# A change to a kernel

A Trainium2 kernel in raw Bass. Each change is traced through the code before it is run; then its result is given, and at the end why.

## The inputs

From the reference program:

~~~python
kernel_name = 'mk_metaformer_d2_conv_nhwc768_r4_6e9143'
~~~

The reference program's inputs, by name, type and shape:

~~~text
x: float32 [8, 16, 16, 192]
L0_conv_w_qkv: float32 [576, 192]
L0_conv_b_qkv: float32 [576]
L0_conv_w_proj: float32 [192, 192]
L0_conv_b_proj: float32 [192]
L0_ffn_Wg: float32 [32, 192]
L0_ffn_e_bias: float32 [32]
L0_ffn_W_gate_up: float32 [32, 192, 928]
L0_ffn_W_down: float32 [32, 464, 192]
L0_ffn_Wsg: float32 [192, 928]
L0_ffn_Wsu: float32 [192, 928]
L0_ffn_Wsd: float32 [928, 192]
L1_conv_Wq: float32 [192, 192]
L1_conv_bq: float32 [192]
L1_conv_Wk: float32 [192, 192]
L1_conv_bk: float32 [192]
L1_conv_Wv: float32 [192, 192]
L1_conv_bv: float32 [192]
L1_conv_Wo: float32 [192, 192]
L1_conv_bo: float32 [192]
L1_ffn_norm1_w: float32 [192]
L1_ffn_w_qkv: float32 [192, 288]
L1_ffn_w_out: float32 [192, 192]
L1_ffn_norm2_w: float32 [192]
L1_ffn_w_router: float32 [192, 16]
L1_ffn_w_gate_up: float32 [16, 192, 768]
L1_ffn_w_down: float32 [16, 384, 192]
~~~

## The kernel

This version passes the check below. Parts that the changes do not touch are left out, as marked.

~~~python
from contextlib import ExitStack
import numpy as np
import concourse.bass as bass
from concourse import mybir
P = 128
B, IMG, C = 8, 16, 192
NT = B * IMG * IMG // P
TOK = NT * P
NH, HD = 12, 16
WIN = 7
KC, KP = 2, C // 2
E0, I0, IS0, TOP0, CAP = 32, 464, 928, 6, 48
SLOT = 64
NPAIR = E0 // 2
DC0 = 4
DP0 = I0 // DC0
SC = IS0 // DP0
E1, FF, NKV = 16, 384, 3
REP = NH // NKV
DC1 = FF // P
NSORT = 2 * TOK // P + E1
KW0 = 11 * IMG
BIG = 3.0e38
NEG = -1.0e30
RING = 2
# ... lines 26 to 29 left out
ALU = mybir.AluOpType
ACT = mybir.ActivationFunctionType
AX = mybir.AxisListType.X
CF = {}
CB = {}
def _lay(table, items):
    at = 0
    for name, n in items:
        table[name] = (at, n)
        at += n
    return at
NCF = _lay(CF, [("ident", P), ("iota_slot", CAP), ("iota_tok", P), ("cos", 2 * HD), ("sin", 2 * HD),
                ("pick", E0), ("tiles", 16), ("sorted", NSORT), ("half", 2), ("neg", 10)])
NCB = _lay(CB, [("identb", P), ("tri", P), ("ones", P), ("mask_n", 4 * KW0), ("mask_w", 512),
                ("mask_c0", 512), ("mask_c1", 512), ("tokinfo", 6)])
def constants():
# ... lines 46 to 48 left out
    def put(arr, table, name, val):
        at, n = table[name]
        arr[:, at:at + n] = np.asarray(val, np.float32).reshape(P, n) if np.ndim(val) > 1 else val
# ... lines 52 to 76 left out
    put(b, CB, "mask_w", np.tile(w, (1, 4)))
    c0 = np.where(p[:, None] >= p[None], 0.0, NEG)
    put(b, CB, "mask_c0", np.tile(c0, (1, 4)))
    k2 = np.arange(2 * P)
    put(b, CB, "mask_c1", np.tile(np.where(P + p[:, None] >= k2[None], 0.0, NEG), (1, 2)))
# ... lines 82 to 85 left out
    def __init__(self, name, kinds, dve_links):
        self.name = name
        self.groups = []
        self.last_of_tile = {}
        for t, width, k0, kw, pieces, mask in kinds:
            for h0 in range(0, NH, width):
                self.groups.append((t, list(range(h0, h0 + width)), k0, kw, pieces, mask))
            self.last_of_tile[t] = len(self.groups) - 1
        self.n = len(self.groups)
        self.by_dve = (self.n + 1) // 2
        self.by_act = self.n // 2
NEIGH = Attention("n", [(0, 2, 0, KW0, [(0, P, 0), (P, KW0 - P, 1)], ("mask_n", 0)),
                        (1, 2, 2 * P - KW0, KW0, [(0, KW0 - P, 2), (KW0 - P, P, 1)], ("mask_n", 2 * KW0))], 0)
WINDOW = Attention("w", [(0, 4, 0, P, [(0, P, 0)], ("mask_w", 0)),
                         (1, 4, P, P, [(0, P, 1)], ("mask_w", 0))], 0)
CAUSAL = Attention("c", [(0, 4, 0, P, [(0, P, 0)], ("mask_c0", 0)),
                         (1, 2, 0, 2 * P, [(0, P, 0), (P, P, 1)], ("mask_c1", 0))], 0)
LINKS = {"A": 32, "B": 10, "C": 58}
UPTO = "G"
def build(nc, d, out):
    ctx = ExitStack()
    with ctx:
        def sb(name, shape, dt=F32):
            return ctx.enter_context(nc.sbuf_tensor(name, shape, dt))
        def sem(name):
            return ctx.enter_context(nc.semaphore(name))
        cf = sb("cf", [P, NCF])
        cb = sb("cb", [P, NCB], BF16)
        def cst(name):
            at, n = CF[name]
            return cf[:, at:at + n]
        def cstb(name, off=0, n=None):
            at, m = CB[name]
            return cb[:, at + off:at + off + (n if n is not None else m - off)]
# ... lines 120 to 138 left out
        R = sb("R", [P, E1 * (GU1 + DN1)])
# ... lines 140 to 142 left out
        def carve(words, at_end):
            if at_end:
                high[0] -= words
                start = high[0]
            else:
                start = low[0]
                low[0] += words
            assert low[0] <= high[0], (low, high)
            return R[:, start:start + words]
# ... lines 152 to 156 left out
        xn = carve(2 * C, True).rearrange("p (t c) -> p t c", t=2)
# ... lines 158 to 188 left out
        tokinfo = sb("tokinfo", [P, 2, 3], BF16)
# ... lines 190 to 217 left out
        BK = [ctx.enter_context(nc.psum_tensor(f"bank{j}", [P, 512], F32)) for j in range(8)]
        S0, S1, T0, T1, O0, O1, M0, M1 = BK
        SCORE, PT, OB = [S0, S1, M0, M1], [T0, T1], [O0, O1]
        GATE = [T0, T1, O0, O1, S0, S1]
        def gate_act(c):
            return probs[0:DP0, (c % 6) // 2, (c % 2) * 256:(c % 2) * 256 + 256]
        rows0 = nc.dram_tensor("rows0", [TOK, C + E0], F32)
        sorted_x = nc.dram_tensor("sorted_x", [NSORT * P, C], F32)
        sorted_y = nc.dram_tensor("sorted_y", [NSORT * P, C], F32)
        rows0_t = rows0[:, :].rearrange("(i t p) c -> i p t c", t=2, p=P)
        S = {}
        def s(name):
            if name not in S:
                S[name] = sem(name)
            return S[name]
        def per_image(a, name):
            return {"scores": a.n, "max": a.n, "exp": a.n, "pt": a.n, "pv": a.n, "pta": a.by_act, "ptd": a.by_dve,
                    "read": 2, "norm": 2, "qkT": 4 if a is CAUSAL else 6, "qkTa": 3,
                    "qkTd": 1 if a is CAUSAL else 3, "qkv": 2 if a is CAUSAL else 3,
                    "v": 0 if a is CAUSAL else 1}.get(name, 1)
        def psem(name):
            return s(f"att_{name}")
        def count(a, name, i, k):
            if a is NEIGH:
                return i * per_image(a, name) + k
            turn = per_image(WINDOW, name) + per_image(CAUSAL, name)
            before = B * per_image(NEIGH, name) + (per_image(WINDOW, name) if a is CAUSAL else 0)
            return i * turn + (before + k)
        def await_(eng, a, name, i, k):
            eng.wait_ge(psem(name), count(a, name, i, k))
# ... lines 248 to 264 left out
        def settle():
            nc.vector.memset(scratch[:, 0:1], 0.0)
        class Links:
            def __init__(self, eng, sm, i, per):
                self.eng, self.sm, self.base, self.k, self.per = eng, sm, i * per, 0, per
            def inc(self, ins):
                self.k += 1
                ins.then_inc(self.sm, 1)
            def __call__(self, ins):
                self.inc(ins)
                self.eng.wait_ge(self.sm, self.base + self.k)
            def end(self):
                assert self.k == self.per, (self.sm, self.k)
        def qk_rows(a, t):
            nk = NKV if a is CAUSAL else NH
            return t * NH, 2 * NH + t * nk, nk
        def q_ap(h, t):
            return qkT[:, h, t * P:(t + 1) * P]
        def k_ap(a, h, k0, kw):
            return qkT[:, NH + (h // REP if a is CAUSAL else h), k0:k0 + kw]
        def v_ap(a, h, n, vt):
            return v_sb[0:n, vt, h // REP if a is CAUSAL else h, :]
        def head_groups(a):
            q = [(False, h, 4, (S0, S1)[n % 2]) for n, h in enumerate(range(0, NH, 4))]
            k = [(True, NH, NKV, T0)] if a is CAUSAL else \
                [(True, NH + h, 4, (T0, T1)[n % 2]) for n, h in enumerate(range(0, NH, 4))]
            order = []
            while q or k:
                order += q[:1] + k[:1]
                q, k = q[1:], k[1:]
            return order
        def split_qk(a, i, link):
            nq, nk = 2 * NH, 2 * qk_rows(a, 0)[2]
            f = qk[:, 0:nq + nk, :]
            def part(side, at, n=1, step=1):
                r0, rows = ((0, nq), (nq, nk), (0, nq + nk))[side]
                return qk_parts[:, r0:r0 + rows, at:at + (n - 1) * step + 1:step, :]
            def one(side, at):
                return part(side, at).rearrange("p r s e -> p r (s e)")
            await_(nc.vector, a, "read", i, 2)
            link(nc.vector.tensor_copy(one(2, 0), f))
            link(nc.vector.tensor_tensor(f, f, one(2, 0), ALU.subtract))
            link(nc.vector.tensor_copy(one(2, 1), f))
            link.inc(nc.vector.tensor_tensor(one(0, 5), f[:, 0:nq], one(0, 1), ALU.subtract))
            link(nc.vector.tensor_tensor(one(1, 4), f[:, nq:nq + nk], one(1, 1), ALU.subtract))
            nc.vector.tensor_copy(part(0, 2, 2), part(0, 0, 2))
            nc.vector.tensor_copy(part(0, 4, 2, 2), part(0, 0, 2))
            nc.vector.tensor_copy(one(0, 7), one(0, 5))
            nc.vector.tensor_copy(part(1, 3, 2, 2), part(1, 0).to_broadcast([P, nk, 2, HD]))
            nc.vector.tensor_copy(part(1, 2, 2, 5), part(1, 1).to_broadcast([P, nk, 2, HD]))
            nc.vector.tensor_copy(one(1, 6), one(1, 4)).then_inc(psem("parts"), 1)
        def transpose_qk(pe, a, i):
            await_(pe, a, "parts", i, 1)
            done = {False: 0, True: 0}
            for is_k, h0, heads, bank in head_groups(a):
                if done[is_k] >= 2:
                    await_(pe, a, "qkTd" if is_k else "qkTa", i, done[is_k] - 1)
                done[is_k] += 1
                for h in range(heads):
                    for t in range(2):
                        q0, k0, _ = qk_rows(a, t)
                        row = k0 + h0 - NH + h if is_k else q0 + h0 + h
                        ins = nc.tensor.transpose(bank[:, :].bitcast(BF16)[:, (h * 2 + t) * P:(h * 2 + t + 1) * P],
                                                  qk_parts[:, row, :, :].rearrange("p s e -> p (s e)"), cstb("identb"))
                ins.then_inc(psem("qkT"), 1)
        def attention_pe(pe, a, i):
            await_(pe, a, "qkTa", i, per_image(a, "qkTa"))
            await_(pe, a, "qkTd", i, per_image(a, "qkTd"))
            def scores(u):
                t, heads, k0, kw, _, (mname, moff) = a.groups[u]
                if u >= 4:
                    await_(pe, a, "exp", i, u - 3)
                if u == 2 and a is NEIGH:
                    pe.wait_ge(s("a_done"), i + 1)
                bank = SCORE[u % 4]
# ... lines 340 to 345 left out
            def transposes(u):
                t, heads, k0, kw, pieces, _ = a.groups[u]
                await_(pe, a, "exp", i, u + 1)
                if u >= 2:
                    if u % 2 == 0:
                        await_(pe, a, "ptd", i, u // 2)
                    else:
                        await_(pe, a, "pta", i, u // 2)
                for c, (c0, n, _) in sorted(enumerate(pieces), key=lambda e: -e[1][1]):
# ... lines 355 to 359 left out
            def pv(u):
# ... lines 361 to 363 left out
                if u % 2 == 0:
                    await_(pe, a, "ptd", i, u // 2 + 1)
                else:
                    await_(pe, a, "pta", i, u // 2 + 1)
                for g, h in enumerate(heads):
                    for c, (c0, n, vt) in enumerate(pieces):
                        col = (c * len(heads) + g) * P
                        ins = nc.tensor.matmul(OB[t][:, h * (HD + 1):(h + 1) * (HD + 1)],
                                               probsT[0:n, u % 2, col:col + P], v_ap(a, h, n, vt),
                                               start=(c == 0), stop=(c == len(pieces) - 1))
                ins.then_inc(psem("pv"), 1)
            for u in range(a.n + 3):
                if u < a.n:
                    scores(u)
                if 2 <= u < a.n + 2:
                    transposes(u - 2)
                if u >= 3:
                    pv(u - 3)
            for t in range(2):
                await_(pe, a, "norm", i, t + 1)
                for k in range(KC):
                    ins = nc.tensor.transpose(M0[0:KP, k * 256 + t * P:k * 256 + (t + 1) * P],
                                              o_sb[:, t, :].rearrange("p (f k) -> p k f", k=KC)[:, k, :], ident)
            ins.then_inc(psem("oT"), 1)
        def project(pe, a, w, i):
            await_(pe, a, "oTc", i, 1)
            for t in range(2):
                for k in range(KC):
                    ins = nc.tensor.matmul(M1[:, t * C:(t + 1) * C], xnT[:, k, t * P:(t + 1) * P], w[:, k, :],
                                           start=(k == 0), stop=(k == KC - 1))
            ins.then_inc(psem("proj"), 1)
        def attention_dve(dve, a, i, link):
            def copy_pt(u):
                _, heads, _, _, pieces, _ = a.groups[u]
                await_(dve, a, "pt", i, u + 1)
                if u >= 2:
                    await_(dve, a, "pv", i, u - 1)
                w = len(heads) * P
                for c, (_, n, _) in enumerate(pieces):
                    ins = nc.vector.tensor_copy(probsT[0:n, u % 2, c * w:(c + 1) * w], PT[u % 2][0:n, c * w:(c + 1) * w])
                ins.then_inc(psem("ptd"), 1)
            def normalise(t):
                await_(dve, a, "pv", i, a.last_of_tile[t] + 1)
                ov = OB[t][:, 0:NH * (HD + 1)].rearrange("p (h e) -> p h e", e=HD + 1)
                link(nc.vector.reciprocal(rden[:, t, :], ov[:, :, HD]))
                nc.vector.tensor_tensor(o_sb[:, t, :].rearrange("p (h e) -> p h e", e=HD), ov[:, :, 0:HD],
                                        rden[:, t, :].unsqueeze(2).to_broadcast([P, NH, HD]), ALU.mult)\
                    .then_inc(psem("norm"), 1)
            for u in range(a.n + 4):
                if u < a.n:
                    _, heads, _, kw, _, _ = a.groups[u]
                    await_(dve, a, "scores", i, u + 1)
                    g = len(heads)
                    nc.vector.tensor_reduce(neg_max[:, u % 4, 0:g],
                                            SCORE[u % 4][:, 0:g * kw].rearrange("p (g k) -> p g k", g=g),
                                            AX, ALU.max, negate=True).then_inc(psem("max"), 1)
                if 2 <= u < a.n + 2 and u % 2 == 0:
                    copy_pt(u - 2)
                for t in range(2):
                    if u - 4 == a.last_of_tile[t]:
                        normalise(t)
        def attention_act(act, a, i):
            for u in range(a.n + 2):
                if u < a.n:
                    _, heads, _, kw, _, _ = a.groups[u]
                    await_(act, a, "max", i, u + 1)
                    if u >= 3:
                        await_(act, a, "pt", i, u - 2)
                    for g in range(len(heads)):
                        ins = nc.scalar.activation(probs[:, u % 3, g * kw:(g + 1) * kw],
                                                   SCORE[u % 4][:, g * kw:(g + 1) * kw], ACT.Exp,
                                                   bias=neg_max[:, u % 4, g:g + 1])
                    ins.then_inc(psem("exp"), 1)
                if u >= 2 and u % 2 == 1:
                    v = u - 2
                    _, heads, _, _, pieces, _ = a.groups[v]
                    await_(act, a, "pt", i, v + 1)
                    if v >= 2:
                        await_(act, a, "pv", i, v - 1)
                    w = len(heads) * P
                    for c, (_, n, _) in enumerate(pieces):
                        ins = nc.scalar.activation(probsT[0:n, v % 2, c * w:(c + 1) * w], PT[v % 2][0:n, c * w:(c + 1) * w],
                                                   ACT.Copy)
                    ins.then_inc(psem("pta"), 1)
            await_(act, a, "oT", i, 1)
            nc.scalar.activation(xnT[:, :, :], M0[0:KP, :].rearrange("p (k t) -> p k t", k=KC), ACT.Copy)\
                .then_inc(psem("oTc"), 1)
        def qk_copies_act(act, a, i):
            for n, (is_k, h0, heads, bank) in enumerate(head_groups(a)):
                if not is_k:
                    await_(act, a, "qkT", i, n + 1)
                    nc.scalar.activation(qkT[:, h0:h0 + heads, :].rearrange("p h t -> p (h t)"),
                                         bank[:, :].bitcast(BF16)[:, 0:heads * 256], ACT.Copy,
                                         scale=float(HD) ** -0.5).then_inc(psem("qkTa"), 1)
        def qk_copies_dve(dve, a, i):
            for n, (is_k, h0, heads, bank) in enumerate(head_groups(a)):
                if is_k:
                    await_(dve, a, "qkT", i, n + 1)
                    nc.vector.tensor_copy(qkT[:, h0:h0 + heads, :].rearrange("p h t -> p (h t)"),
                                          bank[:, :].bitcast(BF16)[:, 0:heads * 256]).then_inc(psem("qkTd"), 1)
        def transpose_pair(pe, src):
            for t in range(2):
                for k in range(KC):
                    ins = nc.tensor.transpose(M0[0:KP, k * 256 + t * P:k * 256 + (t + 1) * P],
                                              src[:, t, 0:C].rearrange("p (f k) -> p k f", k=KC)[:, k, :], ident)
            return ins
        def copy_pair(dst):
            return nc.scalar.activation(dst[:, :, :], M0[0:KP, :].rearrange("p (k t) -> p k t", k=KC), ACT.Copy)
        def conv_qkv_pe(pe, a, w, i):
            for t, bank in ((0, S0), (1, S1)):
# ... lines 474 to 477 left out
            for t in range(2):
                for k in range(KC):
                    ins = nc.tensor.matmul(OB[t][:, 0:C], xnT[:, k, t * P:(t + 1) * P], w[:, k, 2 * C:3 * C],
                                           start=(k == 0), stop=(k == KC - 1))
            if a is NEIGH:
                n = KW0 - P
                for k in range(KC):
# ... lines 485 to 487 left out
        def conv_qkv_dve(dve, a, brow, i):
            for t, bank in ((0, S0), (1, S1)):
                await_(dve, a, "qkv", i, t + 1)
                nc.vector.tensor_tensor(qk.rearrange("p (s t h) e -> p s t (h e)", s=2, t=2)[:, :, t, :],
                                        bank[:, 0:2 * C].rearrange("p (s n) -> p s n", s=2),
                                        brow[:, 0:2 * C].rearrange("p (s n) -> p s n", s=2), ALU.add)\
                    .then_inc(psem("read"), 1)
            await_(dve, a, "qkv", i, 3)
            parts = [(P, 0, O0[:, 0:C]), (P, 1, O1[:, 0:C])]
            if a is NEIGH:
                parts.append((KW0 - P, 2, O0[0:KW0 - P, C:2 * C]))
            for n, vt, src in parts:
                ins = nc.vector.tensor_tensor(v_sb[0:n, vt, :, 0:HD], src.rearrange("p (h e) -> p h e", e=HD),
                                              brow[0:n, 2 * C:3 * C].rearrange("p (h e) -> p h e", e=HD), ALU.add)
            ins.then_inc(psem("v"), 1)
        def turns(eng, n, body):
            with eng.Fori(0, n - 1) as i:
                body(i, True)
            body(n - 1, False)
        def tile_x(i, t):
            return x_all[:, bass.ds(2 * i + t, 1), :].rearrange("p a c -> p (a c)")
        def image_x(i):
            return x_all[:, bass.ds(2 * i, 2), :]
        def two(psum_cols):
            return psum_cols.rearrange("p (t c) -> p t c", t=2)
        def ln_stats(link, i, ready):
            settle()
            for t in range(2):
                (link if t else link.inc)(nc.vector.bn_stats(stats[:, t, :], tile_x(i, t)))
            settle()
            for t in range(2):
                ins = nc.vector.bn_aggr(mean_var[:, t, :], stats[:, t, :])
            ins.then_inc(ready, 1)
        def ln_apply(dst, i):
            for t in range(2):
                ins = nc.vector.tensor_scalar(dst[:, t, 0:C], tile_x(i, t), mean_var[:, t, 0:1], rstd[:, t:t + 1],
                                              ALU.subtract, ALU.mult)
            return ins
        EARLY = high[0] // GU1
# ... lines 527 to 534 left out
        def chunked(w):
            return w.rearrange("(p k) n -> p k n", k=KC)
        @block.sync
        def _(sp):
# ... lines 539 to 541 left out
            for dst, src in ((wqkv, chunked(d["L0_conv_w_qkv"])), (wproj, chunked(d["L0_conv_w_proj"])),
                             (brow, d["brow0"]), (wg0, chunked(d["L0_ffn_Wg"])), (ebias, d["ebias"]),
                             (wsg, chunked(d["L0_ffn_Wsg"])), (wsu, chunked(d["L0_ffn_Wsu"])),
                             (wsd, d["L0_ffn_Wsd"].rearrange("(c p) n -> p c n", p=DP0))):
                sp.dma_start(dst[:, :] if len(dst.shape) == 2 else dst[:, :, :], src).then_inc(s("wa_loaded"), 16)
            def load_pair(jj, r):
                sp.dma_start(ring_gu[r].rearrange("p h k f -> p h (k f)"), gu0_d[r][jj]).then_inc(s(f"ring{r}"), 16)
                sp.dma_start(ring_dn[r].rearrange("p h c f -> p h (c f)"), dn0_d[r][jj]).then_inc(s(f"ring{r}"), 16)
# ... lines 550 to 559 left out
            for dst, src in ((wqkv, chunked(d["L1_conv_w"])), (wproj, chunked(d["L1_conv_Wo"])), (brow, d["brow1"])):
                sp.dma_start(dst[:, :] if len(dst.shape) == 2 else dst[:, :, :], src).then_inc(s("wc_loaded"), 16)
            with sp.Fori(1, NPAIR // 2) as jj:
                for r in range(2):
# ... lines 564 to 585 left out
        def _(pool):
            def root(link, src, scale, eps):
                link(nc.gpsimd.tensor_tensor(rstd[:, :], src, cst("neg")[:, scale:scale + 2], ALU.mult))
                link(nc.gpsimd.tensor_tensor(rstd[:, :], rstd[:, :], cst("neg")[:, eps:eps + 2], ALU.add))
                return nc.gpsimd.tensor_tensor(rstd[:, :], rstd[:, :], cst("neg")[:, 0:2], ALU.pow)
            pool.wait_ge(s("const_loaded"), 32)
            link = Links(pool, s("a_pool"), 0, 0)
            def a_root(link, k, eps):
                pool.wait_ge(s("a_var"), k)
                root(link, mean_var[:, :, 1], ONE, eps).then_inc(s("a_rstd"), 1)
            a_root(link, 1, EPS6)
            def a_body(i, more):
                link = Links(pool, s("a_pool"), i, 4)
                link.base = link.base + 2
                if more:
                    a_root(link, 2 * i + 2, EPS6)
                    a_root(link, 2 * i + 3, EPS5)
                else:
                    a_root(link, 2 * i + 2, EPS5)
# ... lines 605 to 621 left out
            def c_root(link, name, k, src, scale, eps):
                pool.wait_ge(s(name), k)
                root(link, src, scale, eps).then_inc(s("c_rstd"), 1)
            mv, ss = mean_var[:, :, 1], sumsq[:, :]
            c_root(Links(pool, s("c_pool"), 0, 0), "c_var", 1, mv, ONE, EPS6)
            def c_body(i, more):
                link = Links(pool, s("c_pool"), i, 8)
                link.base = link.base + 2
                c_root(link, "c_var", 2 * i + 2, mv, ONE, EPS5)
                c_root(link, "c_ss", 2 * i + 1, ss, PER_C, EPS6)
                if more:
                    c_root(link, "c_var", 2 * i + 3, mv, ONE, EPS6)
                c_root(link, "c_ss", 2 * i + 2, ss, PER_C, EPS6)
                pool.wait_ge(s("c_mr"), i + 1)
                nc.gpsimd.tensor_copy(m_all[:, bass.ds(2 * i, 2), :], row0[:, :, 0:C]).then_inc(s("c_m"), 1)
            turns(pool, B, c_body)
            if UPTO == "G":
# ... lines 639 to 641 left out
                for n in range(NT):
                    for k in range(2):
                        pool.indirect_dma_start(out=sorted_x[:, :],
                                                out_offset=bass.IndirectOffsetOnAxis(slots_i[:, k, n:n + 1], 0),
                                                in_=m_all[:, n, :], in_offset=None).then_inc(s("scattered"), 16)
                pool.wait_ge(s("scattered"), 16 * 2 * NT)
                with pool.Fori(0, NSORT // 2) as n:
# ... lines 649 to 663 left out
        def _(act):
            act.wait_ge(s("const_loaded"), 32)
            act.wait_ge(s("wa_loaded"), 16 * 8)
            def a_head(i, k):
                act.wait_ge(s("a_xT"), k)
                copy_pair(xnT).then_inc(s("a_xTc"), 1)
            a_head(0, 1)
            qk_copies_act(act, NEIGH, 0)
            def a_body(i, more):
                attention_act(act, NEIGH, i)
                if more:
                    a_head(i + 1, i + 2)
                act.wait_ge(s("a_tT"), i + 1)
                copy_pair(xnT).then_inc(s("a_tTc"), 1)
                act.wait_ge(s("a_logits"), i + 1)
                nc.scalar.activation(expl[:, :, :], two(M1[:, 0:2 * E0]), ACT.Exp, scale=-1.0).then_inc(s("a_expl"), 1)
                for c in range(SC):
                    act.wait_ge(s("a_gu"), SC * i + c + 1)
                    if c >= 6:
                        act.wait_ge(s("a_h"), SC * i + c - 5)
                    nc.scalar.activation(gate_act(c), GATE[c % 6][0:DP0, 0:256], ACT.Silu).then_inc(s("a_silu"), 1)
                if more:
                    qk_copies_act(act, NEIGH, i + 1)
            turns(act, B, a_body)
            def b_rows(jj):
                act.wait_ge(s("b_xT"), jj + 1)
                nc.scalar.activation(xsT[:, :, :, :], M0[0:KP, :].rearrange("p (r k t) -> p r k t", r=2, k=KC),
                                     ACT.Copy).then_inc(s("b_xTc"), 1)
            b_rows(0)
            def b_body(jj, more):
                for r in range(2):
                    act.wait_ge(s(f"b_gu{r}"), jj + 1)
                    nc.scalar.activation(h_sb[:, r, :], (S0, O0)[r][:, 0:I0], ACT.Silu).then_inc(s(f"b_silu{r}"), 1)
                act.wait_ge(s("b_hT0"), jj + 1)
                nc.scalar.activation(hTs[0:DP0, 0, :], PT[0][0:DP0, :], ACT.Copy).then_inc(s("b_hTc0"), 1)
                if more:
                    b_rows(jj + 1)
            turns(act, NPAIR // 2, b_body)
            def c_copy(k):
                act.wait_ge(s("c_xT"), k)
                copy_pair(xnT).then_inc(s("c_xTc"), 1)
            c_copy(1)
            qk_copies_act(act, WINDOW, 0)
            def c_body(i, more):
                attention_act(act, WINDOW, i)
                def squares(n):
                    act.wait_ge(s("c_u"), 2 * i + n + 1)
                    for t in range(2):
                        ins = nc.scalar.activation(tmp[:, t, :], u_sb[:, t, :], ACT.Square, accum_out=sumsq[:, t:t + 1])
                    ins.then_inc(s("c_ss"), 1)
# ... lines 714 to 719 left out
                squares(1)
                c_copy(3 * i + (4 if more else 3))
                act.wait_ge(s("c_negmax"), i + 1)
                for t in range(2):
# ... lines 724 to 729 left out
            if UPTO == "G":
                def f_rows(n):
                    act.wait_ge(s("f_xT"), n + 2)
                    nc.scalar.activation(xsT[:, :, :, :], M0[0:KP, :].rearrange("p (r k t) -> p r k t", r=2, k=KC),
                                         ACT.Copy).then_inc(s("f_xTc"), 1)
                f_rows(0)
                def f_body(n, more):
                    for r in range(2):
                        act.wait_ge(s(f"f_gu{r}"), n + 1)
                        nc.scalar.activation(h_sb[:, r, 0:FF], (S0, O0)[r][:, 0:FF], ACT.Silu)\
                            .then_inc(s(f"f_silu{r}"), 1)
                    act.wait_ge(s("f_hT0"), n + 1)
                    nc.scalar.activation(hTs[:, 0, 0:FF], PT[0][:, 0:FF], ACT.Copy).then_inc(s("f_hTc0"), 1)
                    if more:
                        f_rows(n + 1)
                turns(act, NSORT // 2, f_body)
        @block.vector
        def _(dve):
            dve.wait_ge(s("const_loaded"), 32)
            nc.vector.memset(v_sb[:, :, :, :], 1.0)
            nc.vector.memset(choice[:, :, :, :], BIG)
            nc.vector.memset(before0[:, :], 0.0)
            nc.vector.memset(before_all[:, 0, :], 0.0)
            nc.vector.memset(ids_acc[:, :, :], 0.0)
            nc.vector.tensor_copy(cb[:, :], y0_words[:, 0:NCB])
            nc.vector.tensor_copy(tokinfo[:, :, :], y0_words[:, CB["tokinfo"][0]:NCB].rearrange("p (t n) -> p t n", t=2))
            nc.vector.memset(cmp2[:, :, :], 0.0).then_inc(s("set"), 1)
            dve.wait_ge(s("set"), 1)
            nc.vector.memset(onehot[0][:, :, :], 0.0)
            nc.vector.memset(onehot[1][:, :, :], 0.0)
            ahead = [("a_done", 1), ("c_m", 1), ("row_stored", 16), ("b_yc", 1), ("f_xT", 1), ("f_yc", 1), ("f_stored", 16)]
            for n, (name, by) in enumerate(ahead):
                nc.vector.memset(scratch[:, n + 1:n + 2], 0.0).then_inc(s(name), by)
            dve.wait_ge(s("set"), 1)
            dve.wait_ge(s("x_loaded"), 16)
            dve.wait_ge(s("wa_loaded"), 16 * 8)
            def a_norm(link, i, k):
                ln_stats(link, i, s("a_var"))
                dve.wait_ge(s("a_rstd"), k)
                ln_apply(xn, i).then_inc(s("a_xn"), 1)
            link = Links(dve, s("a_link"), 0, 7)
            a_norm(link, 0, 1)
            conv_qkv_dve(dve, NEIGH, brow, 0)
            split_qk(NEIGH, 0, link)
            link.end()
            qk_copies_dve(dve, NEIGH, 0)
            def a_body(i, more):
                link = Links(dve, s("a_link"), i, LINKS["A"])
                link.base = link.base + 7
                if more:
                    a_norm(link, i + 1, 2 * i + 2)
                attention_dve(dve, NEIGH, i, link)
                await_(dve, NEIGH, "proj", i, 1)
                link(nc.vector.tensor_tensor(tmp[:, :, :], two(M1[:, 0:2 * C]),
                                             brow[:, 3 * C:4 * C].unsqueeze(1).to_broadcast([P, 2, C]), ALU.add))
                link(nc.vector.tensor_tensor(image_x(i), image_x(i), tmp[:, :, :], ALU.add))
                ln_stats(link, i, s("a_var"))
                if more:
                    conv_qkv_dve(dve, NEIGH, brow, i + 1)
                dve.wait_ge(s("a_rstd"), 2 * i + (3 if more else 2))
                dve.wait_ge(s("row_stored"), 16 * i + 16)
                ln_apply(row0, i).then_inc(s("a_tn"), 1)
                if more:
                    split_qk(NEIGH, i + 1, link)
                dve.wait_ge(s("a_expl"), i + 1)
                link(nc.vector.tensor_scalar(sig[:, :, :], expl[:, :, :], 1.0, None, ALU.add))
                link(nc.vector.reciprocal(sig[:, :, :], sig[:, :, :]))
                link(nc.vector.tensor_tensor(choice[:, :, 0, 0:E0], sig[:, :, :],
                                             ebias[:, :].unsqueeze(1).to_broadcast([P, 2, E0]), ALU.add))
                n = E0 + 8 - TOP0
                settle()
                for t in range(2):
                    (link if t else link.inc)(nc.vector.max(top8[:, t, 0, :], choice[:, t, 0, 0:n]))
                settle()
                for t in range(2):
                    (link if t else link.inc)(nc.vector.match_replace(left[:, t, 0, 0:n], top8[:, t, 0, :], choice[:, t, 0, 0:n], NEG))
                link(nc.vector.tensor_scalar(mask[:, :, :], left[:, :, 0, 0:E0], NEG / 2, None, ALU.is_le))
                nc.vector.tensor_copy(mask_b[:, :, :], mask[:, :, :]).then_inc(s("a_mask"), 1)
                link(nc.vector.tensor_tensor(expl[:, :, :], sig[:, :, :], mask[:, :, :], ALU.mult))
                link(nc.vector.tensor_reduce(wsum[:, :, 0], expl[:, :, :], AX, ALU.add))
                link(nc.vector.tensor_scalar(wsum[:, :, 0], wsum[:, :, 0], 1e-20, None, ALU.add))
                link(nc.vector.reciprocal(wsum[:, :, 1], wsum[:, :, 0]))
                for t in range(2):
                    ins = nc.vector.tensor_scalar(row0[:, t, C:C + E0], expl[:, t, :], wsum[:, t, 1:2], 2.5,
                                                  ALU.mult, ALU.mult)
                ins.then_inc(s("a_row"), 1)
                for c in range(SC):
                    dve.wait_ge(s("a_silu"), SC * i + c + 1)
                    nc.vector.tensor_tensor(hT[:, c, :], gate_act(c), GATE[c % 6][0:DP0, 256:512], ALU.mult).then_inc(s("a_h"), 1)
                if more:
                    qk_copies_dve(dve, NEIGH, i + 1)
                link(nc.vector.tensor_scalar(sig[:, :, :], mask[:, :, :], -4096.0, 4096.0, ALU.mult, ALU.add))
                dve.wait_ge(s("a_pos"), i + 1)
                link(nc.vector.tensor_tensor(pos[:, :, :], two(M1[:, 0:2 * E0]), sig[:, :, :], ALU.add))
                for t in range(2):
                    ins = nc.vector.tensor_tensor(onehot[t][:, :, 0:CAP],
                                                  cst("iota_slot").unsqueeze(1).to_broadcast([P, E0, CAP]),
                                                  pos[:, t, :].unsqueeze(2).to_broadcast([P, E0, CAP]), ALU.is_equal)
                ins.then_inc(s("a_onehot"), 1)
                for t in range(2):
                    link(nc.vector.tensor_tensor(before0[:, :], before0[:, :], mask_b[:, t, :], ALU.add))
                dve.wait_ge(s("a_ids"), i + 1)
                link(nc.vector.tensor_tensor(ids_acc[:, :, :], ids_acc[:, :, :],
                                             M1[:, 64:64 + 3 * NPAIR].rearrange("p (j n) -> p j n", n=3), ALU.add))
                link(nc.vector.tensor_scalar(tokinfo[:, :, 0], tokinfo[:, :, 0], 2.0, None, ALU.add))
                dve.wait_ge(s("a_shared"), i + 1)
                link(nc.vector.tensor_tensor(image_x(i), image_x(i), two(M0[:, 0:2 * C]), ALU.add))
                nc.vector.memset(scratch[:, 15:16], 0.0).then_inc(s("a_done"), 1)
                if more:
                    link.end()
            turns(dve, B, a_body)
            nc.vector.scalar_tensor_tensor(ids_f[:, :], ids_acc[:, :, 0], float(P), ids_acc[:, :, 1], ALU.mult, ALU.add)\
                .then_inc(s("b_link"), 1)
            dve.wait_ge(s("b_link"), 1)
            nc.vector.tensor_copy(ids_rel[:, :], ids_f[:, :])
            nc.vector.tensor_copy(ids_i[:, :], ids_f[:, :]).then_inc(s("b_idf"), 1)
            def slot_weights(link, jj):
                for r in range(2):
                    dve.wait_ge(s(f"xs{r}"), 16 * jj + 16)
                    link(nc.vector.tensor_tensor(wslot[:, r, 0:2], xs[:, r, bass.ds(4 * jj + 2 * r + C, 2)], cst("half"),
                                                 ALU.mult))
                    link(nc.vector.tensor_tensor(wsl[:, r, 0:1], wslot[:, r, 0:1], wslot[:, r, 1:2], ALU.add))
                    nc.vector.tensor_tensor(wsl[:, r, 1:2], wsl[:, r, 0:1],
                                            ids_acc[:, bass.ds(2 * jj + r, 1), 2], ALU.mult).then_inc(s(f"b_wslot{r}"), 1)
            def b_body(jj, more):
                link = Links(dve, s("b_done"), jj, LINKS["B"])
                slot_weights(link, jj)
                for r in range(2):
                    dve.wait_ge(s(f"b_silu{r}"), jj + 1)
                    nc.vector.tensor_tensor(h_sb[:, r, :], h_sb[:, r, :], (S1, O1)[r][:, 0:I0], ALU.mult)\
                        .then_inc(s(f"b_h{r}"), 1)
                dve.wait_ge(s("b_hT1"), jj + 1)
                nc.vector.tensor_copy(hTs[0:DP0, 1, :], PT[1][0:DP0, :]).then_inc(s("b_hTc1"), 1)
                dve.wait_ge(s("b_y"), jj + 1)
                for r in range(2):
                    dve.wait_ge(s(f"b_wslot{r}"), jj + 1)
                    link(nc.vector.tensor_scalar(y_f[:, r, :], M1[:, r * C:(r + 1) * C], wsl[:, r, 1:2], None, ALU.mult))
                def part(k):
                    return y0_all[:, bass.ds(2 * jj, 2), k, :]
# ... lines 869 to 877 left out
            def c_onehot(link, i):
                for t in range(2):
                    for j in range(NPAIR):
                        ins = nc.vector.tensor_scalar(comb_s[:, t, j, :], cst("iota_tok"), ids_rel[:, j:j + 1], None,
                                                      ALU.is_equal)
                    ins.then_inc(s("c_onehot"), 1)
                    dve.wait_ge(s("c_onehot"), 2 * i + t + 1)
                    link(nc.vector.tensor_scalar(ids_rel[:, :], ids_rel[:, :], float(-P), None, ALU.add))
            def c_combine(link, i):
                dve.wait_ge(s("c_comb"), i + 1)
                link(nc.vector.tensor_tensor(image_x(i), image_x(i), two(T0[:, 0:2 * C]), ALU.add))
                ln_stats(link, i, s("c_var"))
            def c_norm(i, k):
                dve.wait_ge(s("c_rstd"), k)
                ln_apply(xn, i).then_inc(s("c_xn"), 1)
            link = Links(dve, s("c_link"), 0, 10)
            c_onehot(link, 0)
# ... lines 895 to 900 left out
            def c_body(i, more):
                link = Links(dve, s("c_link"), i, LINKS["C"])
                link.base = link.base + 10
                attention_dve(dve, WINDOW, i, link)
                await_(dve, WINDOW, "proj", i, 1)
                link(nc.vector.tensor_tensor(tmp[:, :, :], two(M1[:, 0:2 * C]),
                                             brow[:, 3 * C:4 * C].unsqueeze(1).to_broadcast([P, 2, C]), ALU.add))
                link(nc.vector.tensor_tensor(image_x(i), image_x(i), tmp[:, :, :], ALU.add))
                ln_stats(link, i, s("c_var"))
                dve.wait_ge(s("c_rstd"), 4 * i + 2)
                link(ln_apply(u_sb, i))
                nc.vector.memset(scratch[:, 13:14], 0.0).then_inc(s("c_u"), 1)
                link(nc.vector.tensor_tensor(image_x(i), image_x(i), u_sb[:, :, :], ALU.add))
                if more:
                    c_onehot(link, i + 1)
                def rms(n, dst, k):
                    dve.wait_ge(s("c_rstd"), k)
                    for t in range(2):
                        ins = nc.vector.scalar_tensor_tensor(dst[:, t, 0:C], u_sb[:, t, :], rstd[:, t:t + 1],
                                                             norm_w[:, n, :], ALU.mult, ALU.mult)
                    return ins
                rms(0, xn, 4 * i + 3).then_inc(s("c_xn"), 1)
                if more:
                    c_combine(link, i + 1)
                nq = 15 * HD
                for t, bank in ((0, S0), (1, S1)):
# ... lines 927 to 933 left out
                    for r0, h0, n in ((q0, 0, NH), (k0, NH, nk)):
                        c, sn = rope_c[:, h0:h0 + n, :], rope_s[:, h0:h0 + n, :]
                        link.inc(nc.vector.tensor_tensor(qk[:, r0:r0 + n, 0:h], c[:, :, 0:h], sn[:, :, h:HD], ALU.subtract))
                        (link if h0 else link.inc)(nc.vector.tensor_tensor(qk[:, r0:r0 + n, h:HD], sn[:, :, 0:h], c[:, :, h:HD], ALU.add))
                    nc.vector.tensor_copy(v_sb[:, t, 0:NKV, 0:HD],
                                          bank[:, nq:nq + NKV * HD].rearrange("p (h e) -> p h e", e=HD))\
# ... lines 940 to 951 left out
                dve.wait_ge(s("c_m"), i + 1)
                rms(1, row0, 4 * i + (5 if more else 4)).then_inc(s("c_mr"), 1)
                if more:
                    split_qk(WINDOW, i + 1, link)
# ... lines 956 to 997 left out
            def elink(ins):
                done[0] += 1
                ins.then_inc(s("e_link"), 1)
                dve.wait_ge(s("e_link"), done[0])
# ... lines 1002 to 1030 left out
            def f_body(n, more):
                for r in range(2):
                    dve.wait_ge(s(f"f_silu{r}"), n + 1)
                    nc.vector.tensor_tensor(h_sb[:, r, 0:FF], h_sb[:, r, 0:FF], (S1, O1)[r][:, 0:FF], ALU.mult)\
                        .then_inc(s(f"f_h{r}"), 1)
                dve.wait_ge(s("f_hT1"), n + 1)
                nc.vector.tensor_copy(hTs[:, 1, 0:FF], PT[1][:, 0:FF]).then_inc(s("f_hTc1"), 1)
                dve.wait_ge(s("f_y"), n + 1)
                dve.wait_ge(s("f_stored"), 16 * n + 16)
                nc.vector.tensor_copy(y_f[:, :, :], two(M1[:, 0:2 * C])).then_inc(s("f_yc"), 1)
            turns(dve, NSORT // 2, f_body)
            for n in range(NT):
# ... lines 1043 to 1052 left out
        def _(pe):
# ... lines 1054 to 1056 left out
            def a_head(i):
                pe.wait_ge(s("a_xn"), i + 1)
                transpose_pair(pe, xn).then_inc(s("a_xT"), 1)
                pe.wait_ge(s("a_xTc"), i + 1)
                conv_qkv_pe(pe, NEIGH, wqkv, i)
            a_head(0)
            transpose_qk(pe, NEIGH, 0)
            def a_body(i, more):
                attention_pe(pe, NEIGH, i)
                project(pe, NEIGH, wproj, i)
                if more:
                    a_head(i + 1)
                pe.wait_ge(s("a_tn"), i + 1)
                transpose_pair(pe, row0).then_inc(s("a_tT"), 1)
                pe.wait_ge(s("a_tTc"), i + 1)
                for t in range(2):
                    for k in range(KC):
                        ins = nc.tensor.matmul(M1[:, t * E0:(t + 1) * E0], xnT[:, k, t * P:(t + 1) * P], wg0[:, k, :],
                                               start=(k == 0), stop=(k == KC - 1))
                ins.then_inc(s("a_logits"), 1)
                for c in range(SC):
                    if c == 2 and more:
                        await_(pe, NEIGH, "v", i + 1, 1)
                    if c == 4 and more:
                        await_(pe, NEIGH, "read", i + 1, 2)
                    if c >= 6:
                        pe.wait_ge(s("a_h"), SC * i + c - 5)
                    for half, w in ((0, wsg), (1, wsu)):
                        for k in range(KC):
                            ins = nc.tensor.matmul(GATE[c % 6][0:DP0, half * 256:(half + 1) * 256],
                                                   w[:, k, c * DP0:(c + 1) * DP0], xnT[:, k, :],
                                                   start=(k == 0), stop=(k == KC - 1))
                    ins.then_inc(s("a_gu"), 1)
                pe.wait_ge(s("a_mask"), i + 1)
                tri, ones = cstb("tri"), cstb("ones")
                nc.tensor.matmul(M1[:, 0:E0], tri, mask_b[:, 0, :], start=True, stop=False)
                nc.tensor.matmul(M1[:, 0:E0], ones, before0[:, :], start=False, stop=True)
                nc.tensor.matmul(M1[:, E0:2 * E0], tri, mask_b[:, 1, :], start=True, stop=False)
                nc.tensor.matmul(M1[:, E0:2 * E0], ones, mask_b[:, 0, :], start=False, stop=False)
                nc.tensor.matmul(M1[:, E0:2 * E0], ones, before0[:, :], start=False, stop=True)\
                    .then_inc(s("a_pos"), 1)
                pe.wait_ge(s("a_h"), SC * i + SC)
                if more:
                    transpose_qk(pe, NEIGH, i + 1)
                for t in range(2):
                    for c in range(SC):
                        ins = nc.tensor.matmul(M0[:, t * C:(t + 1) * C], hT[:, c, t * P:(t + 1) * P], wsd[:, c, :],
                                               start=(c == 0), stop=(c == SC - 1))
                ins.then_inc(s("a_shared"), 1)
                pe.wait_ge(s("a_onehot"), i + 1)
                for j in range(NPAIR):
                    for t in range(2):
                        ins = nc.tensor.matmul(M1[:, 64 + 3 * j:67 + 3 * j],
                                               onehot[t][:, 2 * j:2 * j + 2, :].rearrange("p a b -> p (a b)"),
                                               tokinfo[:, t, :], start=(t == 0), stop=(t == 1))
                ins.then_inc(s("a_ids"), 1)
            turns(pe, B, a_body)
            pe.wait_ge(s("a_done"), B + 1)
            def b_rows(jj):
                for r in range(2):
                    pe.wait_ge(s(f"xs{r}"), 16 * jj + 16)
                    for k in range(KC):
                        ins = nc.tensor.transpose(M0[0:KP, r * 256 + k * P:r * 256 + (k + 1) * P],
                                                  xs[:, r, 0:C].rearrange("p (f k) -> p k f", k=KC)[:, k, :], ident)
                ins.then_inc(s("b_xT"), 1)
# ... lines 1122 to 1156 left out
            def c_comb(i):
                for t in range(2):
                    pe.wait_ge(s("c_onehot"), 2 * i + t + 1)
                    for j in range(NPAIR):
                        for k in range(3):
                            ins = nc.tensor.matmul(T0[:, t * C:(t + 1) * C], comb_s[:, t, j, :], y0_all[:, j, k, :],
                                                   start=(j == 0 and k == 0), stop=(j == NPAIR - 1 and k == 2))
                ins.then_inc(s("c_comb"), 1)
            def c_norm(src, k):
                pe.wait_ge(*src)
                transpose_pair(pe, row0 if src[0] is s("c_mr") else xn).then_inc(s("c_xT"), 1)
                pe.wait_ge(s("c_xTc"), k)
            c_comb(0)
# ... lines 1170 to 1210 left out
            def f_rows(n):
                for r in range(2):
                    pe.wait_ge(s(f"f_loaded{r}"), 16 * n + 16)
                    for k in range(KC):
                        ins = nc.tensor.transpose(M0[0:KP, r * 256 + k * P:r * 256 + (k + 1) * P],
                                                  xs[:, r, 0:C].rearrange("p (f k) -> p k f", k=KC)[:, k, :], ident)
                ins.then_inc(s("f_xT"), 1)
# ... lines 1218 to 1247 left out
SHAPES = {"x": (TOK, C), "cf": (P, NCF), "cb": (P, NCB), "L0_conv_w_qkv": (C, 3 * C), "L0_conv_w_proj": (C, C),
# ... lines 1249 to 1253 left out
def kernel(**inputs):
# ... lines 1255 to 1259 left out
    def rows(*vs):
        return np.ascontiguousarray(np.broadcast_to(np.concatenate(vs)[None], (P, sum(len(v) for v in vs))))
# ... lines 1262 to 1278 left out
    for name, shape in SHAPES.items():
# ... lines 1280 to 1282 left out
        d[name] = nc.dram_tensor(f"in_{name}", v.shape, _mybir.dt.from_np(v.dtype), kind="ExternalInput").ap()
    out = nc.dram_tensor("out_x", (TOK, C), F32, kind="ExternalOutput").ap()
# ... lines 1285 to 1288 left out
~~~

## The check

Each version is built for the chip and then run in the instruction-level simulator with its race detector on. The run must end, and the outputs must be finite and agree with the reference within bounds. A version can fail by a data race, a semaphore race, a deadlock, NaN or inf, wrong values, a read of memory that it has not written, or a refusal by the build. The simulator fills memory that was never written with NaN and refuses most reads of bytes that still belong to an earlier tile.

## Change 1, to the kernel above

~~~diff
--- before.py
+++ after.py
@@ -392,7 +392,7 @@
                     ins = nc.tensor.matmul(M1[:, t * C:(t + 1) * C], xnT[:, k, t * P:(t + 1) * P], w[:, k, :],
                                            start=(k == 0), stop=(k == KC - 1))
             ins.then_inc(psem("proj"), 1)
-        def attention_dve(dve, a, i, link):
+        def attention_dve(dve, a, i, link, between={}):
             def copy_pt(u):
                 _, heads, _, _, pieces, _ = a.groups[u]
                 await_(dve, a, "pt", i, u + 1)
@@ -419,6 +419,8 @@
                                             AX, ALU.max, negate=True).then_inc(psem("max"), 1)
                 if 2 <= u < a.n + 2 and u % 2 == 0:
                     copy_pt(u - 2)
+                if u in between:
+                    between[u]()
                 for t in range(2):
                     if u - 4 == a.last_of_tile[t]:
                         normalise(t)
@@ -764,11 +766,11 @@
             dve.wait_ge(s("x_loaded"), 16)
             dve.wait_ge(s("wa_loaded"), 16 * 8)
             def a_norm(link, i, k):
-                ln_stats(link, i, s("a_var"))
-                dve.wait_ge(s("a_rstd"), k)
-                ln_apply(xn, i).then_inc(s("a_xn"), 1)
+                return (lambda: ln_stats(link, i, s("a_var")),
+                        lambda: (dve.wait_ge(s("a_rstd"), k), ln_apply(xn, i).then_inc(s("a_xn"), 1)))
             link = Links(dve, s("a_link"), 0, 7)
-            a_norm(link, 0, 1)
+            for step in a_norm(link, 0, 1):
+                step()
             conv_qkv_dve(dve, NEIGH, brow, 0)
             split_qk(NEIGH, 0, link)
             link.end()
@@ -776,9 +778,8 @@
             def a_body(i, more):
                 link = Links(dve, s("a_link"), i, LINKS["A"])
                 link.base = link.base + 7
-                if more:
-                    a_norm(link, i + 1, 2 * i + 2)
-                attention_dve(dve, NEIGH, i, link)
+                attention_dve(dve, NEIGH, i, link,
+                              dict(zip((4, 6), a_norm(link, i + 1, 2 * i + 2))) if more else {})
                 await_(dve, NEIGH, "proj", i, 1)
                 link(nc.vector.tensor_tensor(tmp[:, :, :], two(M1[:, 0:2 * C]),
                                              brow[:, 3 * C:4 * C].unsqueeze(1).to_broadcast([P, 2, C]), ALU.add))
@@ -828,12 +829,12 @@
                 ins.then_inc(s("a_onehot"), 1)
                 for t in range(2):
                     link(nc.vector.tensor_tensor(before0[:, :], before0[:, :], mask_b[:, t, :], ALU.add))
+                dve.wait_ge(s("a_shared"), i + 1)
+                link(nc.vector.tensor_tensor(image_x(i), image_x(i), two(M0[:, 0:2 * C]), ALU.add))
                 dve.wait_ge(s("a_ids"), i + 1)
                 link(nc.vector.tensor_tensor(ids_acc[:, :, :], ids_acc[:, :, :],
                                              M1[:, 64:64 + 3 * NPAIR].rearrange("p (j n) -> p j n", n=3), ALU.add))
                 link(nc.vector.tensor_scalar(tokinfo[:, :, 0], tokinfo[:, :, 0], 2.0, None, ALU.add))
-                dve.wait_ge(s("a_shared"), i + 1)
-                link(nc.vector.tensor_tensor(image_x(i), image_x(i), two(M0[:, 0:2 * C]), ALU.add))
                 nc.vector.memset(scratch[:, 15:16], 0.0).then_inc(s("a_done"), 1)
                 if more:
                     link.end()
~~~

### Trace

1. The hunks in order.
 - `attention_dve` gains `between={}`. No buffer is touched.
 - Inside its `u` loop, after `copy_pt(u - 2)` and before `normalise`, `between[u]()` is called.
 - `a_norm` now returns two callables: `ln_stats` (scratch, stats, mean_var, x_all, semaphores a_link and a_var) and the pair of the a_rstd wait and `ln_apply(xn, i)` (mean_var, rstd, x_all, xn, a_xn). The prologue calls both in order.
 - `a_body` no longer runs `a_norm` before attention. It passes the two steps at u = 4 and u = 6 when `more` holds.
 - At the tail, the `a_shared` wait and the image add from M0 move ahead of the `a_ids` wait, the ids add from M1 and the tokinfo update.

2. Is the Python sound? `dict(zip((4, 6), a_norm(...)))` gives {4: stats, 6: apply}. The conditional covers the whole dict, so the last body passes `{}`. `link`, `i` and `k` are parameters of `a_norm`, so the closures hold the right objects. WINDOW and CAUSAL calls take the empty default, which is only read. NEIGH has 12 heads in width 2 for two tiles, so a.n = 12 and `range(a.n + 4)` is 0..15. Both keys are reached exactly once.

3. Do the link numbers still match? In a looping body, stats give 2 and two normalises give 2. The projection gives 2 and the second stats 2. `split_qk` gives 5 (four waited, one `inc`). Sigmoid and choice give 3, max 2, match_replace 2, mask 1, the weight chain 4, sig 1, pos 1, before0 2, ids 1, tokinfo 1 and image 1. The sum is 32 = LINKS["A"]. The prologue is 2 + 5 = 7, the added base. Numbers are assigned in emitted order, all on the Vector queue: stats take 1 and 2, the normalise at u = 9 takes 3, the one at u = 15 takes 4. Each `self.base + self.k` still equals the total of increments emitted so far, and no other printed engine increments a_link. `assert self.k == self.per` holds.

4. Could the a_var and a_rstd counts have shifted? Prologue: a_var = 1, and Pool answers with a_rstd = 1. Body i = 0: stats for image 1 at u = 4 bring a_var to 2. Pool's `a_root(link, 2 * i + 2, EPS6)` waits for 2 and brings a_rstd to 2. At u = 6 Vector waits for 2. After the projection, stats for image 0 bring a_var to 3, Pool brings a_rstd to 3, and `2 * i + 3` is met. For i = 3 the values are 8 and 9. The last body, i = 7, has only a_var 16 and the wait for 16. EPS6 still goes with the first root and EPS5 with the second, so the values stay right. Part of the Pool section after these roots is left out; the roots themselves are printed.

5. What happens to mean_var, stats and rstd between u = 4 and u = 6? The u = 5 trip issues a reduction into neg_max. The u = 6 trip issues another, then `copy_pt(4)` into probsT. None names those three buffers. Pool's reads of mean_var end before `.then_inc(s("a_rstd"), 1)` can be seen, and the next bn_aggr comes only after that wait and after `ln_apply(xn)`. Pool rewrites rstd only at a_var = 2i+3, raised by a Vector instruction placed behind `ln_apply(xn)` and the waited links of normalise and projection. The reuse is closed.

6. Is same-engine visibility damaged by the new neighbours? The Trainium skill's Vector page warns that consecutive Vector operations without a wait may read stale data. At u = 4 the instruction in front of the step is `copy_pt(2)`; `ln_stats` opens with `settle()` and reads x_all rows of image i+1, which nothing in phase A has written yet (body i adds into `image_x(i)`). Both bn_stats are linked, and bn_aggr reaches `ln_apply` through the Pool handshake. No new unfenced producer and reader pair appears.

7. Can xn be overwritten too early or read too soon? In body i it is written at u = 6, and PE reads it in `a_head(i + 1)` behind `pe.wait_ge(s("a_xn"), i + 2)`. The previous reader was the transpose in `a_head(i)`; its a_xT led to ACT's copy, to a_xTc, to the qkv matmuls, and Vector awaited qkv 3 in `conv_qkv_dve` for image i before body i. That orders the write. xn was carved under its own words and printed attention buffers do not index it.

8. Can the wait in the middle of attention close a cycle? At u = 6, Vector has already emitted max 7 and the copy of group 4. It now waits for Pool, whose root needs only a_var, already raised at u = 4. PE and ACT in attention may pause for max, ptd or pv, but Pool needs nothing from them in this root. PE's need for a_xn arises after `project`, which requires both normalises, at u = 9 and 15, so a_xn has been emitted by then. At u = 2 `scores` waits for a_done i+1, raised at the end of the preceding body (or seeded to 1 for i = 0). There is no circular wait.

9. Tail swap: does waiting for a_shared first block PE? PE raises a_shared, then waits for a_onehot, then raises a_ids. Vector raised a_onehot before both before0 links. Either order of the two waits is therefore met, and the new order matches PE's.

10. Is a bank touched by two engines at once? The image add reads M0 while PE may run the ids matmuls into M1. The PSUM page of the skill gives different banks as free of collision. M0 has been finished by the shared matmuls (a_shared sits on the last). PE's next M0 write is `scores(2)` of body i+1, behind a_done i+2. M1 is next written by `scores(3)`, behind it on the same queue. The ids add is linked, the tokinfo update is linked, and only then does the memset raise a_done.

11. tokinfo is changed after a_ids, which sits on the last matmul reading it, and PE's next read comes behind the next body's a_onehot. ids_acc is read after the loop, behind its link. The image add touches x_all, disjoint from both. The arithmetic is only permuted between independent buffers. Moved operands keep their engines and memories, so no operand rule newly applies.

12. Weighing: no fault was found. Left-out parts of `scores` and `transposes` do not name the moved buffers in any printed line. The riskiest new access is the xn write at u = 6 from rstd; `dve.wait_ge(s("a_rstd"), k)` with k = 2i+2 closes it on the producer side, and PE's a_xn wait on the reader side. The forecast is that this version passes.

Verdict before the run: it passes the check (chance of passing: 95 in 100).

### Result

The version passed the check.

## Why change 1 passed

A near version failed with a data race:

~~~text
RaceCondition: Single-core race (core 0)
WRITE(tokinfo) without proper synchronization with prior op READ(tokinfo) which is PE instruction #342, but this WRITE is only synchronized with PE instructions through #309.
Prior Instruction I-3444 :  PE Matmult out=[dt.float32@bank7_set+88:[[512, 128], [1, 3]]] in=[dt.bfloat16@tokinfo_set:[[6, 128], [1, 3]], dt.bfloat16@R_set+37304:[[67584, 128], [1, 128]]] start_tensor_calc=True stop_tensor_calc=False tile_size=(128, 128) tile_position=(0, 0) 
[cut]
~~~

From that version to this one:

~~~diff
--- before.py
+++ after.py
@@ -830,5 +830,4 @@
                 for t in range(2):
                     link(nc.vector.tensor_tensor(before0[:, :], before0[:, :], mask_b[:, t, :], ALU.add))
-                link(nc.vector.tensor_scalar(tokinfo[:, :, 0], tokinfo[:, :, 0], 2.0, None, ALU.add))
                 dve.wait_ge(s("a_shared"), i + 1)
                 link(nc.vector.tensor_tensor(image_x(i), image_x(i), two(M0[:, 0:2 * C]), ALU.add))
@@ -836,4 +835,5 @@
                 link(nc.vector.tensor_tensor(ids_acc[:, :, :], ids_acc[:, :, :],
                                              M1[:, 64:64 + 3 * NPAIR].rearrange("p (j n) -> p j n", n=3), ALU.add))
+                link(nc.vector.tensor_scalar(tokinfo[:, :, 0], tokinfo[:, :, 0], 2.0, None, ALU.add))
                 nc.vector.memset(scratch[:, 15:16], 0.0).then_inc(s("a_done"), 1)
                 if more:
~~~

The result is a pass. The tail is where it could most easily break, because Vector updates `tokinfo` in place and PE's ids matmuls read it as an operand. Those matmuls start once `a_onehot` is raised. Vector raises it just before the `before0` links, so Vector's own queue order does not show that they are done. The line that keeps it right is `dve.wait_ge(s("a_ids"), i + 1)`: `a_ids` is incremented by the last matmul of the loop over `j` and `t`. In this version the `tokinfo` add stands after that wait.

The near version put the add directly after the `before0` links, ahead of both the `a_shared` and `a_ids` waits. Its message names exactly this pair: a WRITE of `tokinfo` against PE #342, a matmul into bank7 (`M1`) reading `tokinfo`, with the write ordered only through #309. Offset 88, if counted in elements, is 64 + 3·8, so likely `j` = 8, and `start_tensor_calc=True` fits `t` = 0. #309 then lies 33 earlier, 16 shared matmuls and 17 ids matmuls back, so in a looping body it is likely the last transpose of `transpose_qk`, whose `qkT` Vector awaits in `qk_copies_dve` (in the last body it would be the matmul carrying `a_pos`); the message does not name it.

The deciding rule comes from the code and the message: overwriting an operand that another engine reads needs a wait from which its last reader's completion follows.

On a chip. No chip run of this version is shown, and a pass in the simulator leaves that open.

The trace in hindsight. Step 11 decided it: `tokinfo` is "changed after a_ids, which sits on the last matmul reading it". The recount gives 32 links per looping body and 7 in the prologue, normalise at u = 9 and 15, and a_var 8 and 9 for i = 3, as written. Step 7 leans on the qkv count of 3, whose increments are in left-out lines of `conv_qkv_pe`. Step 12 leans on left-out parts of `scores` and `transposes`; the pass settles both for the simulator. Steps 4 and 8, the Pool handshake inside attention, are settled likewise: the run ended. Step 12 named the xn write as riskiest, while the near version broke at `tokinfo`, which step 11 had already closed.

To carry over. When waits and in-place updates are reordered at a loop's tail, check for each updated buffer that the wait on its last reader on another engine, here `a_ids` for `tokinfo`, still stands before the write.
